# A change to a kernel

A Trainium2 kernel in raw Bass. Each change is traced through the code before it is run; then its result is given, and at the end why.

## The inputs

The reference program's inputs, by name, type and shape:

~~~text
x: float32 [4, 512, 256]
ctx_1024: float32 [4, 512, 256]
mask_1x1xSxS2_ik0: int32 [1, 1, 512, 512]
L0_xattn_Wq: float32 [256, 256]
L0_xattn_bq: float32 [256]
L0_xattn_Wk: float32 [256, 256]
L0_xattn_bk: float32 [256]
L0_xattn_Wv: float32 [256, 256]
L0_xattn_bv: float32 [256]
L0_xattn_Er: float32 [512, 16]
L0_ffn_router_w: float32 [8, 256]
L0_ffn_w1: float32 [8, 1024, 256]
L0_ffn_b1: float32 [8, 1024]
L0_ffn_w2: float32 [8, 256, 1024]
L0_ffn_b2: float32 [8, 256]
L1_xattn_w_q: float32 [256, 256]
L1_xattn_w_k: float32 [256, 256]
L1_xattn_w_v: float32 [256, 256]
L1_xattn_w_o: float32 [256, 256]
L1_ffn_w_gate: float32 [1024, 256]
L1_ffn_w_up: float32 [1024, 256]
L1_ffn_w_down: float32 [256, 1024]
~~~

## The kernel

This version passes the check below. Parts that the changes do not touch are left out, as marked.

~~~python
from contextlib import ExitStack
import concourse.bass as bass
from concourse import mybir
ALU = mybir.AluOpType
ACT = mybir.ActivationFunctionType
AX = mybir.AxisListType
F32 = mybir.dt.float32
BF16 = mybir.dt.bfloat16
I32 = mybir.dt.int32
U32 = mybir.dt.uint32
P = 128
B, S, D = 4, 512, 256
# ... lines 13 to 15 left out
HEADS, DH = 16, 16
NBH = B * HEADS
NI = S // P
E, F, TOPK = 8, 1024, 2
# ... lines 20 to 29 left out
GROUP = 4
ROUND = 2 * GROUP
VW = DH + 1
CG = 32
ROWS = P // GROUP
CAUSAL_UNITS = [[(3, 0, 512)], [(2, 0, 384), (0, 384, 128)], [(1, 0, 256)]]
CAUSAL_KEYS = [[(NI - 1 - i, off, w) for i, off, w in unit] for unit in CAUSAL_UNITS]
def wait(eng, sem, value):
    if isinstance(value, int) and value <= 0:
        return
    eng.wait_ge(sem, value)
def build(nc, a, out):
# ... lines 42 to 45 left out
    REL_W = sum(w for unit in CAUSAL_UNITS for _, _, w in unit)
    x_rows = dram("x_rows", (TOK, D), F32)
    pair_out = dram("pair_out", (TOPK * TOK + SLOT_TILES * P, D), F32)
    rel = [dram(f"rel_{r}", (P, REL_W), F32) for r in range(ROUND)]
    with top:
        def sem(name):
            return nc.alloc_semaphore(name)
        def sb(ctx, name, shape, dt=F32):
            return ctx.enter_context(nc.sbuf_tensor(name, shape, dt))
        def banks(ctx, name, n, dt=F32):
# ... lines 56 to 61 left out
        class LayerNorm:
# ... lines 63 to 75 left out
            def norm(self, dve, c):
# ... lines 77 to 84 left out
                nc.vector.tensor_scalar(ve, self.mv[:, part, 1], LN_EPS, None, ALU.add).then_inc(self.s_var, 1)
# ... lines 86 to 92 left out
                nc.vector.tensor_scalar(t1, t2, -0.5, 1.5, ALU.mult, ALU.add).then_inc(self.s_rs, 1)
# ... lines 94 to 106 left out
            def apply(self, act, c):
                act.wait_ge(self.s_shift, c + 1)
                for t in range(c * self.tiles, (c + 1) * self.tiles):
                    nc.scalar.activation(xn[:, t, :], x[:, t, :], ACT.Identity, bias=self.shift[:, t:t + 1],
                                         scale=self.sd[:, t:t + 1]).then_inc(self.s_xn, 1)
# ... lines 112 to 115 left out
            def turn(self, pe, b):
# ... lines 117 to 123 left out
            def copy(self, act, b):
                for dk in range(DK):
                    act.wait_ge(self.s_tr, DK * b + dk + 1)
                    nc.scalar.copy(xnT[:, dk, b * S:(b + 1) * S], self.ps[dk][:, :]).then_inc(self.s_ev, 1)
        class PieceProjection:
# ... lines 129 to 156 left out
            def copies(self, act, g):
# ... lines 158 to 167 left out
                else:
                    nc.scalar.copy(self.full[:, k, :], self.ps[g % 2][:, :])
                    nc.scalar.copy(self.pieces[:, k, 0, :], self.ps[g % 2][:, :]).then_inc(self.s_full, 1)
# ... lines 171 to 192 left out
        class ContextProjection:
# ... lines 194 to 211 left out
            def copies(self, act, b):
                for t in range(b * NI, (b + 1) * NI):
                    act.wait_ge(self.s_v, t + 1)
                    nc.scalar.copy(V[:, b * HEADS:(b + 1) * HEADS, t % NI, 0:DH],
                                   self.psV[t % 2][:, 0:D].rearrange("p (h d) -> p h d", d=DH)).then_inc(self.s_vev, 1)
                act.wait_ge(self.s_k, DK * (b + 1))
                for eh in range(DK):
                    nc.scalar.copy(ctxT[:, eh, b * S:(b + 1) * S], self.psK[eh][:, :]).then_inc(self.s_kev, 1)
# ... lines 220 to 230 left out
        class KeyPieces:
# ... lines 232 to 241 left out
            def split(self, dve, n):
# ... lines 243 to 249 left out
                elif part == 1:
                    op = nc.vector.tensor_tensor(rest[:, :], full, pieces[:, 0, :], ALU.subtract)
                elif part == 2:
# ... lines 253 to 265 left out
        def run_heads(eng, first, last, step):
            for n in range(first, ROUND):
                step(n, n % ROUND, n // ROUND)
            rounds = NBH // ROUND - 2
            with eng.Fori(1, rounds + 1) as it:
                for r in range(ROUND):
                    step(it * ROUND + r, r, it)
            for n in range((rounds + 1) * ROUND, last + 1):
                step(n, n % ROUND, n // ROUND)
        def stage_of(n, r, it, ahead):
            if isinstance(n, int) and not 0 <= n + ahead < NBH:
                return None
            return n + ahead, (r + ahead) % RING, it * (ROUND // RING) + (r + ahead) // RING
        def group_of(n, r, it, back):
            g = it * (ROUND // GROUP) + (r // GROUP - back)
            if isinstance(n, int) and not 0 <= g < NBH // GROUP:
# ... lines 282 to 286 left out
        class Values:
# ... lines 288 to 301 left out
            def spread_values(self, pool, g, par):
# ... lines 303 to 305 left out
                nc.gpsimd.tensor_tensor(self.spread[par][:, :, :, 0:VW].rearrange("p h j d -> p (h j) d"),
                                        src.rearrange("p h j d -> p (h j) d"),
                                        self.zeros[:, :].unsqueeze(1).broadcast_to([P, GROUP * NI, VW]),
                                        ALU.add).then_inc(self.s_spread, 1)
# ... lines 310 to 320 left out
            def copy_out(self, act, g, par):
                act.wait_ge(self.s_pv, NI * (g + 1))
                wait(act, self.s_turned, g)
                nc.scalar.copy(self.heads[:, :], self.psO[:, :]).then_inc(self.s_heads, 1)
            def turn(self, pe, g, par):
# ... lines 326 to 339 left out
        def causal_attention(er, qf, identb, dmask):
# ... lines 341 to 345 left out
            NP = NBH // 2
            REL, READ, SOFT, EXP = 5, 4, 2, 1
# ... lines 348 to 350 left out
            with ExitStack() as ctx:
# ... lines 352 to 356 left out
                PT = [sb(ctx, f"PT{r}", [P, 2, REL_W]) for r in range(4)]
# ... lines 358 to 363 left out
                s_wr = [sem(f"s_wr{r}") for r in range(ROUND)]
                s_rd = [sem(f"s_rd{r}") for r in range(ROUND)]
                s_back = sem("s_back")
                names = ("emm", "eev", "smm", "soft", "nm", "exp", "tmm", "tev", "seen", "seensp")
                s_emm, s_eev, s_smm, s_soft, s_nm, s_exp, s_tmm, s_tev, s_seen, s_seen_sp = (
# ... lines 369 to 380 left out
                def where(p, h):
                    m = 2 * p + h
                    b, eh, odd, r = m // HEADS, m % HEADS // ROUND, m % ROUND // GROUP, m % GROUP
# ... lines 384 to 393 left out
                def _(sp):
                    def read(p):
                        for h in range(2):
                            slot = (2 * p + h) % ROUND
                            sp.wait_ge(s_wr[slot], 16 * (2 * p // ROUND + 1))
# ... lines 399 to 401 left out
                            skewed = bass.AP(rel[slot].ap().tensor, P - 1, [[REL_W - 1, P], [1, REL_W]])
                            sp.dma_start(bias[p % len(bias)][:, h, :], skewed).then_inc(s_rd[slot], 16)
                    def write(p):
                        sp.wait_ge(s_eev, NU * (p + 1))
                        for h in range(2):
                            slot = (2 * p + h) % ROUND
                            wait(sp, s_rd[slot], 16 * (2 * p // ROUND))
                            sp.dma_start(rel[slot][:, :], stage_of_head(p, h)).then_inc(s_wr[slot], 16)
# ... lines 410 to 414 left out
                    for m in range(NBH - ROUND, NBH):
                        sp.wait_ge(s_wr[m % ROUND], 16 * (m // ROUND + 1))
# ... lines 417 to 426 left out
                def _(pe):
# ... lines 428 to 449 left out
                    def turn_probs(p, u):
                        for h in range(2):
                            if u == 0:
                                pe.wait_ge(s_exp, 2 * p + h + 1)
# ... lines 454 to 463 left out
                    for n in range(-REL, last + 1):
                        early, soft, late = (pair_at(n, k) for k in (REL, SOFT, 0))
                        g, half = divmod(n - 2, 2)
                        for u in range(NU):
# ... lines 468 to 472 left out
                            if late is not None:
                                turn_probs(late, u)
                            if 0 <= g < NBH // GROUP and u < 2:
                                j = 2 * half + u
                                at, w = key_place[j]
                                vals.weigh(pe, g, g % 2, j, s_tev, NU * 2 * (g + 1),
                                           lambda h: PT[(2 * g + h // 2) % 4][:, h % 2, at:at + w])
                        if n % 2 == 0 and 0 <= n // 2 - 2 < NBH // GROUP:
                            vals.turn(pe, n // 2 - 2, 0)
                @block.vector
                def _(dve):
                    vals.clear(dve)
                    for n in range(-SOFT, last + 1):
                        soft, late = (pair_at(n, k) for k in (SOFT, 0))
                        if late is not None and n % 2 == 0:
                            wait(dve, vals.s_pv, NI * (n // 2 - 1))
                        for u, unit in enumerate(units):
                            for h in range(2):
                                if soft is None:
                                    continue
                                m = 2 * soft + h
                                if u == 0:
                                    dve.wait_ge(s_rd[m % ROUND], 16 * (m // ROUND + 1))
                                    if soft >= 3:
                                        dve.wait_ge(s_tmm, NU * (soft - 2))
                                dve.wait_ge(s_smm, piece(soft, u, h) + 1)
                                dve.sem_inc(s_seen, 1)
                                for i, off, w in unit:
                                    at = 512 * u + off
                                    ttr = nc.vector.tensor_tensor_reduce(
                                        out=scores[soft % 3][:, h, at:at + w], in0=psS[:, h, off:off + w],
                                        in1=bias[soft % 3][:, h, at:at + w], scale=1.0, scalar=-3.0e38, op0=ALU.add, op1=ALU.max,
                                        accum_out=mx[:, soft % 3, h, i:i + 1])
                                ttr.then_inc(s_soft, 1)
                            if late is not None:
                                dve.wait_ge(s_tmm, NU * late + u + 1)
                                nc.vector.tensor_copy(PT[late % 4][:, :, 512 * u:512 * u + WU[u]],
                                                      psT[:, :, 0:WU[u]]).then_inc(s_tev, 1)
                            if u == 0 and n % 2 == 1 and 0 <= n // 2 - 2 < NBH // GROUP:
                                vals.divide(dve, n // 2 - 2, n // 2 % 2)
                        if soft is not None:
                            dve.wait_ge(s_soft, 2 * NU * (soft + 1))
                            nc.vector.tensor_scalar(nm[:, soft % 3, :, :], mx[:, soft % 3, :, :], -1.0 / 4, None,
                                                    ALU.mult).then_inc(s_nm, 1)
                @block.gpsimd
                def _(pool):
                    pool.wait_ge(vals.s_zero, 3)
                    for g in range(NBH // GROUP):
                        vals.spread_values(pool, g, g % 2)
                @block.scalar
                def _(act):
                    for n in range(-REL, last + 1):
                        if n % 2 == 0 and 0 <= n // 2 - 2 < NBH // GROUP:
                            vals.copy_out(act, n // 2 - 2, 0)
                        early, soft = (pair_at(n, k) for k in (REL, EXP))
                        if soft is not None:
                            act.wait_ge(s_nm, soft + 1)
                        for u in range(NU):
                            if early is not None:
                                cols, bank = slice(512 * u, 512 * u + WU[u]), relative_bank(early, u)
                                if early >= STAGES and u == 0:
                                    for h in range(2):
                                        m = 2 * (early - STAGES) + h
                                        act.wait_ge(s_wr[m % ROUND], 16 * (m // ROUND + 1))
                                act.wait_ge(s_emm, NU * early + u + 1)
                                if early % STAGES < 2:
                                    nc.scalar.copy(stage[early % STAGES][:, :, cols], bank[:, :, 0:WU[u]]).then_inc(s_eev, 1)
                                else:
                                    nc.scalar.copy(stage_of_head(early, 0)[:, cols], bank[:, 0, 0:WU[u]])
                                    nc.scalar.copy(stage_of_head(early, 1)[:, cols], bank[:, 1, 0:WU[u]]).then_inc(s_eev, 1)
                            if soft is None:
                                continue
                            for h, i in ((0, 3), (0, 2), (0, 0)) if u == 0 else ((0, 1), (1, 3), (1, 2)) if u == 1 else ((1, 0), (1, 1)):
                                at, w = place[i]
                                to = scores[soft % 3][:, h, at:at + w]
                                ex = nc.scalar.activation(to, to, ACT.Exp, bias=nm[:, soft % 3, h, i:i + 1], scale=1.0 / 4)
                                if i == 1:
                                    ex.then_inc(s_exp, 1)
        def masked_attention(mask_bias, maskT, identb, weights):
            KM = KP + 3
            LOAD, SOFT, ROWS = 3, 2, 1
            last = NBH + 2 * GROUP
            with ExitStack() as ctx:
                qk = [sb(ctx, f"mqk{r}", [KM, 2 * S], BF16) for r in range(RING)]
                PT = [sb(ctx, f"mPT{r}", [P, NI, S]) for r in range(ROUND)]
# ... lines 558 to 563 stand in the diff
                vals = Values(ctx, "m")
                weights.begin(ctx)
                psS = banks(ctx, "mpsS", 2)
                psB = banks(ctx, "mpsB", 2)
                psM = ctx.enter_context(nc.psum_tensor("mpsM", [P, 1024], BF16))
                s_qk = [sem(f"s_mqk{r}") for r in range(RING)]
                names = ("one", "smm", "soft", "mp", "mt", "row", "bmm", "exp", "seen", "added")
                s_seen_p = sem("s_mseenp")
                s_one, s_smm, s_soft, s_mp, s_mt, s_row, s_bmm, s_exp, s_seen, s_added = (sem(f"s_m{n}") for n in names)
                block = ctx.enter_context(nc.Block())
                @block.sync
                def _(sp):
                    def step(n, r, it):
                        if h := stage_of(n, r, it, LOAD):
                            m, slot, turn = h
                            wait(sp, s_bmm, NI * (m - RING + 1))
                            load_head(sp, m, qk[slot][0:KP, :], s_qk[slot])
                        if isinstance(n, int) and 0 <= n < 3:
                            weights.load(sp, n)
                    run_heads(sp, -LOAD, last, step)
                @block.tensor
                def _(pe):
                    pe.wait_ge(s_one, RING)
                    def step(n, r, it):
                        soft, rows, late = (stage_of(n, r, it, k) for k in (SOFT, ROWS, 0))
                        if soft:
                            pe.wait_ge(s_qk[soft[1]], 16 * (soft[2] + 1))
                        if late:
                            pe.wait_ge(s_row, late[0] + 1)
                        for i in range(NI):
                            if soft:
                                m, slot, turn = soft
                                wait(pe, s_soft, NI * m + i - 1)
                                nc.tensor.matmul(psS[i % 2][:, :], qk[slot][0:KP, i * P:(i + 1) * P], qk[slot][0:KP, S:2 * S],
                                                 start=True, stop=True).then_inc(s_smm, 1)
                            if late:
# ... lines 600 to 610 stand in the diff
                                m, slot, turn = rows
                                pe.wait_ge(s_mp, 4 * (m + 1))
                                wait(pe, s_row, m)
                                for k in range(NI):
                                    tr = nc.tensor.transpose(psM[KP:KP + 3, k * P:(k + 1) * P], mp[:, slot, k, 0:3], identb[:, :])
                                tr.then_inc(s_mt, 1)
                        if h := group_of(n, r, it, 1):
                            g, par = h
                            vals.weigh(pe, g, par, r % GROUP, s_exp, NI * GROUP * (g + 1),
                                       lambda h: PT[par * GROUP + h][:, r % GROUP, :])
                        if r % GROUP == 1 and (h := group_of(n, r, it, 2)):
                            vals.turn(pe, *h)
                        if isinstance(n, int) and n == 6:
                            weights.total(pe)
                    run_heads(pe, -LOAD, last, step)
                @block.gpsimd
                def _(pool):
                    pool.wait_ge(s_one, RING + 1)
                    pool.wait_ge(vals.s_zero, 3)
# ... lines 630 to 635 stand in the diff
                            wait(pool, s_mt, m - RING + 1)
                            wait(pool, s_mp, 4 * m)
                            pool.sem_inc(s_seen_p, 1)
                            nc.gpsimd.tensor_tensor(mp[:, slot, :, 0], mx[:, slot, :], zero[:, :], ALU.add).then_inc(s_mp, 1)
                            pool.wait_ge(s_mp, 4 * m + 1)
                            nc.gpsimd.tensor_tensor(rest[:, slot, :], mx[:, slot, :], mp[:, slot, :, 0], ALU.subtract).then_inc(s_mp, 1)
                            pool.wait_ge(s_mp, 4 * m + 2)
                            nc.gpsimd.tensor_tensor(mp[:, slot, :, 1], rest[:, slot, :], zero[:, :], ALU.add).then_inc(s_mp, 1)
                            pool.wait_ge(s_mp, 4 * m + 3)
                            nc.gpsimd.tensor_tensor(mp[:, slot, :, 2], rest[:, slot, :], mp[:, slot, :, 1], ALU.subtract).then_inc(s_mp, 1)
                    run_heads(pool, -LOAD, NBH - 1, step)
                @block.vector
                def _(dve):
                    for r in range(RING):
                        nc.vector.memset(qk[r][KP:KM, S:2 * S], -1.0).then_inc(s_one, 1)
                    nc.vector.memset(zero[:, :], 0.0).then_inc(s_one, 1)
                    vals.clear(dve)
                    weights.clear(dve)
                    def step(n, r, it):
                        if h := stage_of(n, r, it, SOFT):
                            wait(dve, s_soft, NI * h[0])
                        late = stage_of(n, r, it, 0)
                        for i in range(NI):
                            if h:
                                m, slot, turn = h
                                dve.wait_ge(s_smm, NI * m + i + 1)
                                dve.sem_inc(s_seen, 1)
                                nc.vector.tensor_tensor_reduce(
                                    out=unused[:, i, :], in0=psS[i % 2][:, :], in1=mask_bias[:, i, :], scale=1.0, scalar=-3.0e38,
                                    op0=ALU.add, op1=ALU.max, accum_out=mx[:, slot, i:i + 1]).then_inc(s_soft, 1)
                            if late and i == 0:
                                m = late[0]
                                dve.wait_ge(s_bmm, NI * m + 1)
                                wait(dve, s_exp, NI * m - 2)
                                nc.vector.tensor_tensor(masked0[:, :], psB[0][:, :], maskT[:, 0, :], ALU.add).then_inc(s_added, 1)
                        if r % GROUP == 2 and (h := group_of(n, r, it, 2)):
                            vals.divide(dve, *h)
                        if isinstance(n, int) and 3 <= n < 6:
                            weights.magnitudes(dve, n - 3)
                        if isinstance(n, int) and n == 7:
                            weights.scales(dve)
                        if isinstance(n, int) and 0 <= n - (NBH - ROUND) < 9:
                            weights.round(dve, *divmod(n - (NBH - ROUND), 3))
                    run_heads(dve, -LOAD, last, step)
                @block.scalar
                def _(act):
                    def step(n, r, it):
                        if r % GROUP == 0 and (h := group_of(n, r, it, 2)):
                            vals.copy_out(act, *h)
                        rows, late = (stage_of(n, r, it, k) for k in (ROWS, 0))
                        if late and r % GROUP == 0:
# ... lines 687 to 693 stand in the diff
                                else:
                                    act.wait_ge(s_bmm, NI * m + j + 1)
                                nc.scalar.activation(PT[r][:, j, :], masked0[:, :] if j == 0 else psB[j % 2][:, :], ACT.Exp,
                                                     scale=1.0 / 4).then_inc(s_exp, 1)
                            if rows and j == 2:
                                m, slot, turn = rows
                                act.wait_ge(s_mt, m + 1)
                                nc.scalar.copy(qk[slot][KP:KM, 0:S], psM[KP:KM, 0:S]).then_inc(s_row, 1)
                    run_heads(act, -LOAD, last, step)
        with ExitStack() as ctx:
            ctxT = sb(ctx, "ctxT", [P, DK, TOK])
            V = sb(ctx, "V", [P, NBH, NI, VW])
            identb = sb(ctx, "identb0", [P, P], BF16)
            dmask = sb(ctx, "dmask", [P, P], BF16)
            mask_bias = sb(ctx, "mask_bias", [P, NI, S])
            wkv_flat = mask_bias[:, :, :].rearrange("p i s -> p (i s)")
            wkv = wkv_flat[:, 0:2 * DK * D].rearrange("p (n k e) -> p n k e", n=2, k=DK)
            s_wkv = sem("s_wkv")
            attn = xn[:, :, :].rearrange("p t d -> p (t d)").rearrange("p (m i d) -> p m i d", i=NI, d=DH)
            def opening(er, qf):
                with ExitStack() as c1:
                    wk, wv, wq = (sb(c1, f"w{n}a", [P, DK, D]) for n in "kvq")
                    bk, bq = (sb(c1, f"b{n}a", [P, DK]) for n in "kq")
                    bv = sb(c1, "bva", [P, D])
                    above = sb(c1, "above", [P, P])
                    odd = sb(c1, "odd", [P, 1])
                    xnb = [sb(c1, f"xnb{i}", [P, DK, S]) for i in range(2)]
                    ln = LayerNorm(c1, "a", calls=B)
                    psK = banks(c1, "psKa", 2)
                    psV = banks(c1, "psVa", 2)
                    names = ("wk", "wv", "wq", "above", "cc", "km", "kev", "vm", "vev", "qm", "qev", "odd")
                    s_wk, s_wv, s_wq, s_above, s_cc, s_km, s_kev, s_vm, s_vev, s_qm, s_qev, s_odd = (sem(f"s_a{n}") for n in names)
                    s_cx = [sem(f"s_cx{b}") for b in range(B)]
                    s_xb = [sem(f"s_xb{b}") for b in range(B)]
                    block = c1.enter_context(nc.Block())
                    @block.sync
                    def _(sp):
                        by_row = lambda name: a[name].rearrange("(k p) e -> p k e", p=P)
                        sp.dma_start(wk[:, :, :], by_row("L0_WkT")).then_inc(s_wk, 16)
                        for b in range(B):
                            cols = slice(b * S, (b + 1) * S)
                            sp.dma_start(ctxT[:, :, cols], a["ctxT"].rearrange("(k p) t -> p k t", p=P)[:, :, cols]).then_inc(s_cx[b], 16)
                            if b == 0:
                                sp.dma_start(wv[:, :, :], by_row("L0_WvT")).then_inc(s_wv, 16)
                                sp.dma_start(bk[:, :], a["L0_bk"]).then_inc(s_wk, 16)
                                sp.dma_start(bv[:, :], bass.AP(a["L0_bv"].tensor, 0, [[0, P], [1, D]])).then_inc(s_wv, 16)
                        for b in range(B):
                            sp.dma_start(x[:, b * NI:(b + 1) * NI, :], a["x"][b].rearrange("(i p) d -> p i d", p=P)).then_inc(s_xb[b], 16)
                        sp.dma_start(ident[:, :], a["ident"]).then_inc(s_const, 16)
                        sp.dma_start(wq[:, :, :], by_row("L0_WqT")).then_inc(s_wq, 16)
                        sp.dma_start(bq[:, :], a["L0_bq"]).then_inc(s_wq, 16)
                        sp.dma_start(odd[:, :], a["odd"]).then_inc(s_wq, 16)
                        sp.dma_start(above[:, :], a["above"]).then_inc(s_above, 16)
                        sp.dma_start(er[:, :], bass.AP(a["ErT"].tensor, 0, [[0, P // DH], [S, DH], [1, S]])).then_inc(s_above, 16)
                        sp.wait_ge(s_above, 32)
                    @block.tensor
                    def _(pe):
                        def keys(g):
                            b, eh = divmod(g, DK)
                            wait(pe, s_kev, g - 1)
                            for dk in range(DK):
                                mm = nc.tensor.matmul(psK[g % 2][:, :], wk[:, dk, eh * P:(eh + 1) * P], ctxT[:, dk, b * S:(b + 1) * S],
                                                      start=(dk == 0), stop=(dk == DK - 1))
                            mm.then_inc(s_km, 1)
                        def values(t):
                            wait(pe, s_vev, t - 1)
                            for dk in range(DK):
                                mm = nc.tensor.matmul(psV[t % 2][:, 0:D], ctxT[:, dk, t * P:(t + 1) * P], wv[:, dk, :],
                                                      start=(dk == 0), stop=(dk == DK - 1))
                            mm.then_inc(s_vm, 1)
                        def queries(g):
                            b, eh = divmod(g, DK)
                            wait(pe, s_qev, g - 1)
                            for dk in range(DK):
                                mm = nc.tensor.matmul(psK[g % 2][:, :], wq[:, dk, eh * P:(eh + 1) * P], xnb[b % 2][:, dk, :],
                                                      start=(dk == 0), stop=(dk == DK - 1))
                            mm.then_inc(s_qm, 1)
                        pe.wait_ge(s_wk, 32)
                        for g in range(B * DK):
                            if g % DK == 0:
# ... lines 774 to 782 left out
                        ln.turn(pe, 0)
                        for b in range(B):
                            if b + 1 < B:
                                ln.turn(pe, b + 1)
# ... lines 787 to 790 left out
                    def _(act):
                        def turned(b):
                            wait(act, s_qm, DK * (b - 1))
                            for dk in range(DK):
                                act.wait_ge(ln.s_tr, DK * b + dk + 1)
                                nc.scalar.copy(xnb[b % 2][:, dk, :], ln.ps[dk][:, :]).then_inc(ln.s_ev, 1)
# ... lines 797 to 811 left out
                    def _(dve):
                        nc.vector.memset(V[:, :, :, DH:VW], 1.0).then_inc(s_cc, 1)
                        dve.wait_ge(s_wv, 32)
                        for b in range(B):
                            for t in range(b * NI, (b + 1) * NI):
                                dve.wait_ge(s_vm, t + 1)
                                nc.vector.tensor_tensor(V[:, b * HEADS:(b + 1) * HEADS, t % NI, 0:DH],
                                                        psV[t % 2][:, 0:D].rearrange("p (h d) -> p h d", d=DH),
                                                        bv[:, :].rearrange("p (h d) -> p h d", d=DH), ALU.add).then_inc(s_vev, 1)
# ... lines 821 to 840 left out
            maskT = sb(ctx, "maskT", [P, NI, S], BF16)
# ... lines 842 to 845 left out
            with nc.cleanup_on_exit():
                with ExitStack() as c2:
# ... lines 848 to 857 left out
                    experts(nc, a, sem, sb, banks, ident, expert_of, src_row, dst_row, w2, s_w2, x_rows, pair_out, s_rows, keys, rings, xnT,
                            mask_bias, maskT)
# ... lines 860 to 865 left out
            masked_attention(mask_bias, maskT, identb, weights)
# ... lines 867 to 869 left out
def closing(nc, a, sem, sb, banks, x, xn, attn, ident, identb, ln, weights, tokens):
    ws = weights.ws
    with ExitStack() as ctx:
# ... lines 873 to 893 left out
        def _(dve):
            def copy(b):
                for i in range(NI):
                    nc.vector.tensor_copy(aN[:, b * NI + i, :].rearrange("p (h d) -> p h d", d=DH),
                                          attn[:, b * HEADS:(b + 1) * HEADS, i, :]).then_inc(s_n, 1)
            nc.vector.memset(minus_magic[:, :], -MAGIC).then_inc(s_mag, 1)
            for b in range(B):
                copy(b)
            def residual(b):
                for t in range(b * NI, (b + 1) * NI):
                    dve.wait_ge(s_mm, t + 1)
                    nc.vector.tensor_tensor(x[:, t, :], po[t % 4][:, 0:D], x[:, t, :], ALU.add).then_inc(s_x, 1)
# ... lines 906 to 931 left out
        def _(pool):
            for t in range(TT):
# ... lines 934 to 936 left out
                nc.gpsimd.tensor_scalar(r[:, t, :], xn[:, t, :], sx[:, t:t + 1], MAGIC, ALU.mult, ALU.add).then_inc(s_r, 1)
# ... lines 938 to 968 left out
        def _(act):
            def copies(c):
                for u in range(c * DK, (c + 1) * DK):
                    dk = u % DK
                    act.wait_ge(s_tr, u + 1)
                    nc.scalar.copy(aT[:, dk, c * S:(c + 1) * S], pt[u % 2][:, :]).then_inc(s_ev, 1)
# ... lines 975 to 978 left out
            def integers_out(c):
                act.wait_ge(s_qt, c + 1)
                nc.scalar.copy(tokens.xqT[:, :, c * S:(c + 1) * S], pxt[c % 2][:, :].rearrange("p (k s) -> p k s", s=S)).then_inc(s_qc, 1)
# ... lines 982 to 1002 left out
def route(nc, a, sem, sb, banks, x, attn, ln, ident, xn, xnT, prob, src_row, dst_row, expert_of, w2, s_w2, x_rows, s_rows, kv, rings):
    C = TT * E
    with ExitStack() as c1:
# ... lines 1006 to 1010 left out
        before = sb(c1, "before", [P, P])
# ... lines 1012 to 1024 left out
        slot = sb(c1, "slot", [P, TOPK * TT])
# ... lines 1026 to 1052 left out
        s_w, s_k, s_mm, s_lg, s_b, s_i, s_d, s_e, s_p, s_oh, s_tot, s_totc, s_rank, s_cnt, s_one, s_place, s_slot = (
            sem(f"s_ro{n}") for n in ("w", "k", "mm", "lg", "b", "i", "d", "e", "p", "oh", "tot", "totc", "rank",
                                      "cnt", "one", "place", "slot"))
# ... lines 1056 to 1073 left out
        def _(pe):
            kv.products(pe, 0)
            kv.products(pe, 1)
            for b in range(B):
                ln.turn(pe, b)
# ... lines 1079 to 1113 left out
        def _(act):
# ... lines 1115 to 1117 left out
            for b in range(B):
                ln.copy(act, b)
            act.wait_ge(s_mm, 1)
            nc.scalar.copy(by_expert[:, :], pl[:, :]).then_inc(s_lt, 1)
            kv.copies(act, 2)
            act.wait_ge(s_d, 1)
            nc.scalar.activation(e12[:, :], d12[:, :], ACT.Exp).then_inc(s_e, 1)
            kv.copies(act, 3)
        @block.vector
        def _(dve):
# ... lines 1128 to 1130 left out
            for t in range(TT):
                b, i = divmod(t, NI)
                to = x[:, t, :].rearrange("p (h d) -> p h d", d=DH)
                nc.vector.tensor_tensor(to, to, attn[:, b * HEADS:(b + 1) * HEADS, i, :], ALU.add).then_inc(s_res, 1)
# ... lines 1135 to 1162 left out
            nc.vector.tensor_scalar(frac[:, :], pc, 1.0 / P, (P - 1) / P - 0.5 + 0.5 / P,
                                    ALU.mult, ALU.add).then_inc(s_place, 1)
            dve.wait_ge(s_place, 1)
            nc.vector.tensor_scalar(whole[:, :], frac[:, :], MAGIC, None, ALU.add).then_inc(s_place, 1)
# ... lines 1167 to 1170 left out
            for e in range(E):
                dve.wait_ge(s_place, 3 + e)
                nc.vector.tensor_tensor(ends[:, e + 1:e + 2], ends[:, e:e + 1], tiles[:, e:e + 1], ALU.add).then_inc(s_place, 1)
# ... lines 1174 to 1177 left out
            nc.vector.tensor_reduce(past_n[:, :], past[:, :, :], AX.X, ALU.add).then_inc(s_past, 1)
# ... lines 1179 to 1181 left out
            nc.vector.scalar_tensor_tensor(out=place[:, :].rearrange("p (t e) -> p t e", e=E),
                                           in0=ends[:, 0:E].unsqueeze(1).broadcast_to([P, TOPK * TT, E]), scalar=float(P),
                                           in1=pr[:, 0:TOPK * C].rearrange("p (t e) -> p t e", e=E),
                                           op0=ALU.mult, op1=ALU.add).then_inc(s_slot, 1)
# ... lines 1186 to 1189 left out
            nc.vector.tensor_reduce(slot[:, :], place[:, :].rearrange("p (t e) -> p t e", e=E), AX.X, ALU.add).then_inc(s_slot, 1)
            dve.wait_ge(s_slot, 3)
            nc.vector.tensor_scalar(tile_f[:, :], slot[:, :], 1.0 / P, -0.5 + 0.5 / P, ALU.mult, ALU.add).then_inc(s_find, 1)
            dve.wait_ge(s_find, 1)
            nc.vector.tensor_scalar(tile_m[:, :], tile_f[:, :], MAGIC, None, ALU.add).then_inc(s_find, 1)
# ... lines 1195 to 1197 left out
            nc.vector.scalar_tensor_tensor(out=pos_of[:, :], in0=tile_of[:, :], scalar=-float(P), in1=slot[:, :],
                                           op0=ALU.mult, op1=ALU.add).then_inc(s_find, 1)
# ... lines 1200 to 1215 left out
            nc.vector.scalar_tensor_tensor(out=row1[:, :], in0=pv[:, 0:SLOT_TILES], scalar=float(P), in1=low[:, :],
                                           op0=ALU.mult, op1=ALU.add).then_inc(s_row, 1)
# ... lines 1218 to 1222 left out
            nc.vector.scalar_tensor_tensor(out=row0[:, :], in0=row1[:, :], scalar=-1.0, in1=second[:, :],
                                           op0=ALU.add, op1=ALU.subtract).then_inc(s_row, 1)
            dve.wait_ge(s_row, 5)
            nc.vector.tensor_scalar(src_row[:, :], row0[:, :], 0.0, None, ALU.max).then_inc(s_row, 1)
            nc.vector.scalar_tensor_tensor(out=dst_row[:, :], in0=row1[:, :], scalar=-1.0, in1=empty[:, :],
                                           op0=ALU.add, op1=ALU.add).then_inc(s_row, 1)
            dve.wait_ge(s_e, 1)
            nc.vector.tensor_scalar(den[:, :], e12[:, :], 1.0, None, ALU.add).then_inc(s_p, 1)
# ... lines 1231 to 1234 left out
def experts(nc, a, sem, sb, banks, ident, expert_of, src_row, dst_row, w2, s_w2, x_rows, pair_out, s_rows, keys, rings, xnT, mask_bias, maskT):
    w1, b2, s_w1, s_b2 = rings.w1, rings.b2, rings.s_w1, rings.s_b2
    with ExitStack() as ctx:
# ... lines 1238 to 1243 left out
        py = banks(ctx, "py", 1)[0]
# ... lines 1245 to 1253 left out
        def run(eng, first, last, step):
# ... lines 1255 to 1257 left out
            with eng.Fori(1, rounds) as it:
                for r in range(RING3):
                    step(it * RING3 + r, r, it)
            for n in range(rounds * RING3, last + 1):
                step(n, n % RING3, n // RING3)
        def tile_at(n, r, it, ahead):
            if isinstance(n, int) and not 0 <= n + ahead < SLOT_TILES:
                return None
            return n + ahead, (r + ahead) % RING3, it + (r + ahead) // RING3
        @block.sync
        def _(sp):
            for m in range(RING3, SLOT_TILES):
# ... lines 1270 to 1272 left out
                if m == MASK_AT:
                    for n, name in enumerate(("mask", "maskT")):
# ... lines 1275 to 1294 left out
        def _(pe):
            pe.wait_ge(s_w2, 16 * E)
            def step(n, r, it):
                if h := tile_at(n, r, it, 1):
                    m, i, turn = h
                    pe.wait_ge(s_xs[i], 16 * (turn + 1))
# ... lines 1301 to 1304 left out
                if h := tile_at(n, r, it, 0):
                    m, i, turn = h
                    pe.wait_ge(s_xc, m + 1)
                    pe.wait_ge(s_w1[i], 16 * (turn + 1))
# ... lines 1309 to 1317 left out
                if h := tile_at(n, r, it, -1):
                    m, i, turn = h
# ... lines 1320 to 1329 left out
        def _(act):
            def step(n, r, it):
                if h := tile_at(n, r, it, 0):
                    m, i, turn = h
# ... lines 1334 to 1343 left out
        def _(dve):
            def step(n, r, it):
                if h := tile_at(n, r, it, 1):
                    m, i, turn = h
# ... lines 1348 to 1350 left out
                if h := tile_at(n, r, it, -1):
                    m, i, turn = h
                    dve.wait_ge(s_y, m + 1)
                    if not isinstance(m, int) or m >= RING3:
                        dve.wait_ge(s_st[i], 16 * turn)
                    dve.wait_ge(s_b2[i], 16 * (turn + 1))
                    nc.vector.tensor_tensor(ys[i], py[:, 0:D], b2[i][:, :], ALU.add).then_inc(s_ye, 1)
                if 0 <= n - 2 < keys.STEPS * keys.PARTS:
                    keys.split(dve, n - 2)
                if n in (MASK_AT + 4, MASK_AT + 5):
                    dve.wait_ge(s_mask, 32)
                    nc.vector.tensor_scalar((mask_bias, maskT)[n - MASK_AT - 4][:, :, :], raw_mask[n - MASK_AT - 4], 0.0, NEG,
# ... lines 1363 to 1366 left out
def combine(nc, sem, sb, x, prob, pair_out, ln, q_proj):
    with ExitStack() as ctx:
# ... lines 1369 to 1384 left out
        def _(dve):
# ... lines 1386 to 1388 left out
            for b in range(B):
                for t in range(b * NI, (b + 1) * NI):
                    dve.wait_ge(s_got[b], 16 * TOPK)
                    for k in range(TOPK):
                        wait(dve, s_x, TOPK * t + k)
                        nc.vector.scalar_tensor_tensor(out=x[:, t, :], in0=got[:, t, k, :], scalar=prob[:, k, t:t + 1],
                                                       in1=x[:, t, :], op0=ALU.mult, op1=ALU.add).then_inc(s_x, 1)
# ... lines 1396 to 1404 left out
        def _(pe):
            for b in range(B):
                ln.turn(pe, b)
# ... lines 1408 to 1411 left out
        def _(act):
# ... lines 1413 to 1415 left out
            for b in range(B):
                ln.root(act, b)
                ln.apply(act, b)
                ln.copy(act, b)
# ... lines 1420 to 1422 left out
class TernaryWeights:
    def __init__(self, nc, a, ctx, sem, sb, banks, spare):
        self.nc, self.a, self.sem, self.sb, self.banks, self.spare = nc, a, sem, sb, banks, spare
        self.q = [sb(ctx, f"wq{n}", [P, 2 * F], BF16) for n in range(3)]
        self.ws = sb(ctx, "ws", [P, 3])
    def begin(self, ctx):
        sem, sb = self.sem, self.sb
        self.w = [self.spare[:, 0, :], self.spare[:, 1, :], sb(ctx, "wf2", [P, 2 * F])]
        self.asum = sb(ctx, "asum", [P, 3])
        self.scale = sb(ctx, "wscale", [P, 3])
# ... lines 1433 to 1442 left out
    def magnitudes(self, dve, n):
        dve.wait_ge(self.s_w[n], 16)
        self.nc.vector.tensor_reduce(self.asum[:, n:n + 1], self.w[n][:, :], AX.X, ALU.add,
# ... lines 1446 to 1450 left out
    def scales(self, dve):
# ... lines 1452 to 1454 left out
        self.nc.vector.reciprocal(self.scale[:, :], self.ws[:, :]).then_inc(self.s_sc, 1)
    def round(self, dve, n, stage):
        w, q = self.w[n][:, :], self.q[n][:, :]
        if stage == 0:
            dve.wait_ge(self.s_sc, 2)
            self.nc.vector.tensor_scalar(w, w, self.scale[:, n:n + 1], MAGIC, ALU.mult, ALU.add).then_inc(self.s_q, 1)
        elif stage == 1:
# ... lines 1462 to 1466 left out
def ffn(nc, sem, sb, banks, x, identb, weights, tokens, out):
    wq, ws = weights.q, weights.ws
    xqT, gs, us = tokens.xqT, tokens.gs, tokens.us
    with ExitStack() as ctx:
# ... lines 1471 to 1487 left out
        py = banks(ctx, "pfy", 2)
# ... lines 1489 to 1494 left out
        def finish(dve, t):
# ... lines 1496 to 1499 left out
            nc.vector.scalar_tensor_tensor(out=y[i][:, :], in0=py[i][:, 0:D], scalar=ys[:, t:t + 1], in1=x[:, t, :],
                                           op0=ALU.mult, op1=ALU.add).then_inc(s_o, 1)
# ... lines 1502 to 1526 left out
        def _(pool):
            for t in range(TT):
                pool.wait_ge(s_hs, 4 * (t + 1))
                wait(pool, s_hq, t - 1)
                nc.gpsimd.tensor_scalar(hr[t % 2][:, :], hh[t % 2][:, :], hs[:, t:t + 1], MAGIC, ALU.mult, ALU.add).then_inc(s_hr, 1)
# ... lines 1532 to 1576 left out
        def _(act):
            def hidden_out(t):
                act.wait_ge(s_ht, t + 1)
                wait(act, s_y, t - 1)
                nc.scalar.copy(hqT[t % 2][:, :], ptx[t % 2][:, :]).then_inc(s_he, 1)
# ... lines 1582 to 1586 left out
            for t in range(TT + 2):
                if t < TT:
                    wait(act, s_h, 2 * (t - 1))
                    for n in range(2):
                        act.wait_ge(s_g, 2 * t + n + 1)
                        nc.scalar.activation(g[t % 2][:, n * 512:(n + 1) * 512], pg[n][:, :], ACT.Silu,
                                             scale=gs[:, t:t + 1]).then_inc(s_si, 1)
# ... lines 1594 to 1597 left out
def kernel(**inputs):
# ... lines 1599 to 1607 left out
    arrays = {
        "x": g["x"],
        "ctxT": t(g["ctx_1024"].reshape(TOK, D)),
        "mask": g["mask_1x1xSxS2_ik0"], "maskT": t(g["mask_1x1xSxS2_ik0"]),
# ... lines 1612 to 1638 left out
~~~

## The check

Each version is built for the chip and then run in the instruction-level simulator with its race detector on. The run must end, and the outputs must be finite and agree with the reference within bounds. A version can fail by a data race, a semaphore race, a deadlock, NaN or inf, wrong values, a read of memory that it has not written, or a refusal by the build. The simulator fills memory that was never written with NaN and refuses most reads of bytes that still belong to an earlier tile.

## Change 1, to the kernel above

~~~diff
--- before.py
+++ after.py
@@ -558,6 +558,8 @@
                 unused = sb(ctx, "unused", [P, NI, S], BF16)
                 mx = sb(ctx, "mmx", [P, RING, NI])
                 masked0 = sb(ctx, "masked0", [P, S])
+                masked2 = sb(ctx, "masked2", [P, S])
+                s_copied, s_hidden = sem("s_mcopied"), sem("s_mhidden")
                 zero = sb(ctx, "mzero", [P, NI])
                 rest = sb(ctx, "mrest", [P, RING, NI])
                 mp = sb(ctx, "mpieces", [P, RING, NI, 4], BF16)
@@ -600,11 +602,13 @@
                                 m, slot, turn = late
                                 if i == 2:
                                     pe.wait_ge(s_added, m + 1)
+                                elif r % 2 == 0 and i == 0:
+                                    wait(pe, s_copied, it * (ROUND // 2) + r // 2)
                                 else:
-                                    wait(pe, s_exp, NI * m + (-1, 0, None, 1)[i])
+                                    wait(pe, s_exp, NI * m + ((None, -1, None, 1), (-1, 0, None, 1))[r % 2][i])
                                 mm = nc.tensor.matmul(psB[i % 2][:, :], qk[slot][:, S + i * P:S + (i + 1) * P], qk[slot][:, 0:S],
-                                                      start=True, stop=(i == 0))
-                                if i > 0:
+                                                      start=True, stop=(i == 0 or (i == 2 and r % 2 == 1)))
+                                if i in (1, 3) or (i == 2 and r % 2 == 0):
                                     mm = nc.tensor.matmul(psB[i % 2][:, :], identb[:, :], maskT[:, i, :], start=False, stop=True)
                                 mm.then_inc(s_bmm, 1)
                             if rows and i == 1:
@@ -630,6 +634,9 @@
                     def step(n, r, it):
                         if r % GROUP == 0 and (h := group_of(n, r, it, 0)):
                             vals.spread_values(pool, *h)
+                        if r % 2 == 1 and stage_of(n, r, it, 0):
+                            pool.wait_ge(s_copied, it * (ROUND // 2) + r // 2 + 1)
+                            nc.gpsimd.tensor_tensor(masked2[:, :], masked2[:, :], maskT[:, 2, :], ALU.add).then_inc(s_hidden, 1)
                         if h := stage_of(n, r, it, SOFT):
                             m, slot, turn = h
                             pool.wait_ge(s_soft, NI * (m + 1))
@@ -687,7 +694,16 @@
                             g, par = group_of(n, r, it, 0)
                             wait(act, vals.s_pv, NI * (g - 1))
                         for j in (1, 0, 2, 3):
-                            if late:
+                            if j == 0 and r % 2 == 0 and (late or n == NBH) and not (isinstance(n, int) and n == 0):
+                                act.wait_ge(s_hidden, it * (ROUND // 2) + r // 2)
+                                nc.scalar.activation(PT[(r - 1) % ROUND][:, 2, :], masked2[:, :], ACT.Exp,
+                                                     scale=1.0 / 4).then_inc(s_exp, 1)
+                            if late and j == 2 and r % 2 == 1:
+                                m, slot, turn = late
+                                act.wait_ge(s_bmm, NI * m + j + 1)
+                                wait(act, s_exp, NI * m)
+                                nc.scalar.copy(masked2[:, :], psB[0][:, :]).then_inc(s_copied, 1)
+                            elif late:
                                 m, slot, turn = late
                                 if j == 0:
                                     act.wait_ge(s_added, m + 1)
~~~

### Trace

1. The diff, hunk by hunk.
- Hunk 1: new SBUF tile `masked2` [128, 512] fp32; new semaphores `s_copied`, `s_hidden`.
- Hunk 2 (TensorE, late stage): new waits before the `psB` matmuls by parity of r; for odd r, i=2 loses the `maskT` matmul and stops at once.
- Hunk 3 (GpSimd): for odd r, waits `s_copied`, adds `maskT[:, 2, :]` into `masked2` in place, increments `s_hidden`.
- Hunk 4 (ScalarE): for odd heads j=2 becomes a copy `psB[0]` to `masked2` (`s_copied`); the Exp of that block into `PT[(r - 1) % ROUND][:, 2, :]` moves to the next step, before j=0.

2. The order of `s_exp` increments. In the late stage r = m % 8, so r and m share parity. All increments come from ScalarE activations, whose queue the Trainium skill (PSUM — Partial Sum Buffer) gives as strict FIFO.
- Head 0: j1=1, j0=2, j2=3, j3=4.
- Head 1: j1=5, j0=6, copy, j3=7.
- Head 2: j1=8, deferred(1)=9, j0=10, j2=11, j3=12.
- Odd m: j1=4m+1, j0=4m+2, j3=4m+3. Even m>0: j1=4m, deferred(m-1)=4m+1, j0=4m+2, j2=4m+3, j3=4m+4.
- Head 63: 253, 254, 255; at n=64 the deferred Exp gives 256. The total stays 4·64.

3. The counters `it * (ROUND // 2) + r // 2`. For even m this is m/2, the number of odd heads below m; for odd m it is (m-1)/2, and GpSimd waits for that plus 1, its own head's copy. At n=2 ScalarE waits `s_hidden` >= 1, at n=64 (it=8, r=0) >= 32, and 32 odd heads supply it. For negative n, `late` is None and `n == NBH` is false; n=0 is excluded, so no Exp reads `masked2` before a copy.

4. Is `psB[1]` overwritten while read?
- Even m, i=1: waits 4m-1, which is j3 of m-1: 4(m-1)+3. For m=2, 7. Closed.
- Odd m, i=1: waits 4m, which is j3 of even m-1. For m=1, 4; for m=3, 12.
- i=3: waits 4m+1, which for odd m is j1 and for even m the deferred Exp that follows j1 (m=0: 1 is j1). Covered.

5. Is `psB[0]` overwritten while read?
- Even m, i=0: the last reader is the copy of head m-1; `wait(pe, s_copied, m/2)` names it.
- Odd m, i=0: waits 4m-1 = 4(m-1)+3, j2 of m-1. For m=1, 3.
- i=2: `s_added` >= m+1 covers the VectorE read, unchanged. The copy waits `s_bmm` >= 4m+3, and `mm.then_inc(s_bmm, 1)` now sits on the single matmul. Each group opens with `start=True`.

6. `masked0`: VectorE waits `s_exp` >= 4m-2 before writing; j0 of m-1 is 4(m-1)+2 = 4m-2 in both parities. For m=3, 10 is j0 of head 2. The position of j0 was kept.

7. `masked2`. Copy(m) must follow deferred(m-2), which counted 4(m-1)+1; `wait(act, s_exp, NI * m)` is larger (m=3: 12 over 9), and 4m has already been issued in step m-1. That deferred Exp waited on `s_hidden` for GpSimd's add of m-2, so the add is ordered too. Add(m) follows copy(m) by `s_copied`; deferred(m) follows add(m) by `s_hidden`. GpSimd touches SBUF only, both inputs start at partition 0, and the add gives the same sum as the identity matmul it replaces.

8. Does `vals.weigh` read `PT` before the deferred Exp writes it? It waits `s_exp` >= 16(g+1). For g=0 the heads are 0..3: head 3 gives 13, 14, 15, and step 4 gives j1(4) = 16, deferred(3) = 17. So 16 is the Exp into `PT[4][:, 1, :]`, not the write of `PT[3][:, 2, :]`. The count is one short for every group but the last, where 256 is the deferred Exp. The body of `weigh` is left out; its call in `causal_attention` passes the same kind of threshold.

9. The read of block 2 happens later than that wait: `PT[par * GROUP + h][:, r % GROUP, :]`, with group g = n//4 - 1. Step 4 reads block 0, step 5 block 1, step 6 block 2. Before the step-6 weigh TensorE has passed other waits: step 4, i=3, waits `s_exp` >= 17, exactly deferred(3), ahead of even the step-4 weigh; step 6 waits up to 25. In general step 4(g+1), i=3, waits 16(g+1)+1. For g=15 there is no late stage at n=64, and 256 includes the deferred Exp. The suspicion of step 8 is closed by the i=3 wait.

10. Does the deferred Exp overwrite `PT[r-1][:, 2, :]` while an older weigh reads it? The slot belonged to group g-2, guarded by `wait(act, vals.s_pv, NI * (g - 1))` at the first step of group g, which precedes every deferred Exp of that group on ScalarE. Deferred(7) at step 8 writes `PT[7]`, group 1; weigh of group 1 at steps 8..11 reads it after 33. No overlap.

11. Can the waits form a cycle? Take step 1 and 2.
- GpSimd step 1: waits copy(1), then `s_soft` >= 16 for head 3. Copy(1) needs `s_bmm` >= 7, from TensorE step 1, i=2. Before it, at i=1, `rows` = head 2 waits `s_mp` >= 12, produced by GpSimd in step 0, before the new wait. No cycle.
- TensorE step 2: i=0 waits copy(1); i=1 waits `s_exp` 7, then `s_mp` >= 16 from GpSimd step 1, which needs copy(1) and VectorE's step-1 soft work, both available.
- ScalarE step 2: j1 needs `s_bmm` >= 10, issued before that `s_mp` wait; deferred(1) needs add(1), which GpSimd reaches after copy(1). TensorE i=3 waits 9, supplied then.
- ScalarE `rows and j == 2` remains after the branch for both parities, so `s_row` counts are unchanged.
- `spread_values` runs at r % 4 == 0, even steps; its waits are left out.

12. The ends. GpSimd runs to n=63 and adds head 63. At n=64 `vals.copy_out` of group 14 comes first on ScalarE, waiting `s_pv` >= 60 from the weigh in steps 60..63, which needs `s_exp` >= 240 and, behind step 63's i=3 wait, 253. Then the deferred Exp gives 256 and weigh(15) proceeds. At step 4k, `copy_out` and the `s_pv` wait concern group k-2, weighed in the preceding four steps. In `Fori` (it = 1..6) `n == NBH` sits behind `late or`, and a symbolic `late` is a tuple, so it is never evaluated; the table index `[r % 2][i]` never picks None, as i=2 and even i=0 take earlier branches.

13. Can `s_copied` or `s_hidden` run ahead of a waiter? Copy(m+2) needs deferred(m), hence add(m), hence GpSimd's wait passed; TensorE's wait for copy(m) precedes the matmuls that copy(m+2) needs. Add(m+2) needs copy(m+2), after ScalarE's `s_hidden` wait. Each semaphore has one incrementing engine. SBUF grows by 2 KiB per partition; the total cannot be formed from the printed lines.

14. Weighing. No race, cycle or wrong operand follows from the printed lines. The riskiest access is weigh's read of `PT[3][:, 2, :]`, whose own threshold is one short; the wait on `s_exp` >= 4m+1 at i=3 closes it. The remaining risk is SBUF space and the omitted `Values` code. The forecast is a pass.

Verdict before the run: it passes the check (chance of passing: 80 in 100).

### Result

The version passed the check. It also gave the right result on a Trainium2 chip.

## Why change 1 passed

A near version failed with a data race:

~~~text
PsumBankConflict: PSUM bank conflict (core 0): PE WRITE(mpsB1) and the earlier Activation READ(mpsB1) both use PSUM bank 6, partitions 0-31, and nothing orders them: the earlier instruction is Activation instruction #819 and engine PE is only synchronized with Activation instructions through #818.
Prior Instruction I-10567 : ACT Activation wait:S[s_mbmm]>=2 out=[dt.float32@mPT0_set+512:[[2048, 128], [1, 512]]] in=[dt.float32@mpsB1_set:[[512, 128], [1, 512]], 0, 0.25, 0] func=ActivationFunctionType.Exp  update:S[s_mexp]++1
[cut]
~~~

From that version to this one:

~~~diff
--- before.py
+++ after.py
@@ -606,5 +606,5 @@
                                     wait(pe, s_copied, it * (ROUND // 2) + r // 2)
                                 else:
-                                    wait(pe, s_exp, NI * m + ((None, -1, None, 0), (-1, 0, None, 1))[r % 2][i])
+                                    wait(pe, s_exp, NI * m + ((None, -1, None, 1), (-1, 0, None, 1))[r % 2][i])
                                 mm = nc.tensor.matmul(psB[i % 2][:, :], qk[slot][:, S + i * P:S + (i + 1) * P], qk[slot][:, 0:S],
                                                       start=True, stop=(i == 0 or (i == 2 and r % 2 == 1)))
@@ -674,5 +674,5 @@
                                 m = late[0]
                                 dve.wait_ge(s_bmm, NI * m + 1)
-                                wait(dve, s_exp, NI * m - (3 if r % 2 == 0 else 1))
+                                wait(dve, s_exp, NI * m - 2)
                                 nc.vector.tensor_tensor(masked0[:, :], psB[0][:, :], maskT[:, 0, :], ALU.add).then_inc(s_added, 1)
                         if r % GROUP == 2 and (h := group_of(n, r, it, 2)):
~~~

The change moves one Exp per odd head into the next step, which shifts the `s_exp` counts of j3 for odd m and of j1 for even m>0. The tightest place is TensorE's i=3 matmul into `psB[1]`, which must follow ScalarE's j=1 Exp of the same head, the reader of that bank.

From the code, j1 is increment 4m+1 for odd m, 4m for even m>0, and 1 for head 0, which has no earlier head whose Exp is deferred. The last entry 1 in `(None, -1, None, 1)` covers all even cases.

The near version has 0 there. That suffices for the bank at m=2 (8 is j1), but at m=0 the value is 0 and `wait` returns on `value <= 0`. The message fits: the earlier read of `mpsB1` waits `s_mbmm>=2` and writes `mPT0_set+512`, which is `PT[0][:, 1, :]`, head 0's j1. The TensorE write is cut from the message; the code leaves only head 0's i=3 matmuls, since the i=1 matmuls precede that read through `s_bmm` and head 1's i=1 matmul waits `s_exp` >= 4. The `s_added` wait before i=2 does not help at m=0, as VectorE has not waited for head 0's j1 Exp before that add. The second hunk changes VectorE's wait before it writes `masked0`; it does not touch `psB[1]` and emits no wait at m=0 in either version, so it has no part in the reported conflict.

The rule comes from the Trainium skill (PSUM — Partial Sum Buffer): two engines on one bank and quadrant at once raise a collision error, so a semaphore must order them. This version also ran correctly on a chip.

The trace in hindsight. Step 4 decided it: "i=3: waits 4m+1 ... (m=0: 1 is j1)" is the case the near version lacks. The counts of step 2 recount correctly (head 2: 8 to 12; head 63: 253 to 255; last deferred Exp 256). Steps 8 and 9 found that weigh's threshold 16(g+1) is one short and closed it with the same i=3 wait. Steps 8 to 10 and 12 rested on the left-out body of `weigh`, and step 11 on the left-out waits of `spread_values`. The result settles both doubts of step 14: the 2 KiB per partition fits, and the omitted `Values` code raised no race in the run.

To carry over. When a change moves an increment of a counting semaphore into another step, write out the increment order for both parities and for the first and last trip, where the moved instruction may be skipped, and recheck every wait on that semaphore. A threshold that evaluates to 0 under a helper like `wait` emits no wait at all.
